# A change to a kernel

A Trainium2 kernel in raw Bass. Each change is traced through the code before it is run; then its result is given, and at the end why.

## The inputs

The reference program's inputs, by name, type and shape:

~~~text
L0_attn_x: float32 [1, 1024, 256]
L0_attn_wq: float32 [256, 256]
L0_attn_wk: float32 [256, 256]
L0_attn_wv: float32 [256, 256]
L0_attn_wo: float32 [256, 256]
L0_ffn_gate_weight: float32 [64, 256]
L0_ffn_w_gate: float32 [64, 256, 96]
L0_ffn_w_up: float32 [64, 256, 96]
L0_ffn_w_down: float32 [64, 96, 256]
~~~

## The kernel

This version passes the check below. Parts that the changes do not touch are left out, as marked.

~~~python
import math
from contextlib import ExitStack
import concourse.bass as bass
from concourse import mybir
F32 = mybir.dt.float32
F32R = mybir.dt.float32r
BF16 = mybir.dt.bfloat16
I32 = mybir.dt.int32
U32 = mybir.dt.uint32
ALU = mybir.AluOpType
ACT = mybir.ActivationFunctionType
AX = mybir.AxisListType
P = 128
N = 1024
D = 256
NT = N // P
DC = D // P
H = 16
DK = D // H
HG = 4
G = H // HG
VW = 32
E = 64
K = 8
I = 96
ROW = 320
EXP, DEST, WGT = D, D + K, D + 2 * K
LROW = D + 3 * K
# ... lines 29 to 33 left out
PAIRS = N * K
# ... lines 35 to 41 left out
NB = 2 * EG
# ... lines 43 to 45 left out
BOUNDED = "the tables are made with first slots clamped to PAIRS and experts to E - 1"
B_BANKS, PV_BANKS, A_BANKS = (0, 1, 2), (3, 4), (5, 6, 7)
T_BANKS, GU_BANKS, DOWN_BANKS, LATE_A_BANKS = (0, 1), (2, 3), (4, 5), (6, 7)
HALF = N // 2
CT = NT // 2
# ... lines 51 to 56 stand in the diff
CHOOSE_STEP, RANK_STEP, WEIGHT_STEP, SCATTER_STEP = 1, 9, 10, 11
SORT_STEP = 12
# ... lines 59 to 65 stand in the diff
HEAD_ROWS = 4 * DK
MAX_ROWS = HEAD_ROWS + 2
SLOTS = 3
def spares_until(q):
    return sum(SPARE_TILES[:max(q, 0)])
# ... lines 71 to 75 left out
def key_tiles(c):
    return list(range((c + 1) * CT))
B_STEPS = [(g, c, kt) for g, c in BLOCKS for kt in key_tiles(c)]
def first_step(m):
    return B_STEPS.index(BLOCKS[m] + (0,))
def last_step(m):
    return first_step(m) + len(key_tiles(BLOCKS[m][1])) - 1
def queries(s):
    g, c, kt = B_STEPS[s]
    return max(kt * P - c * HALF, 0), HALF
def on_diagonal(s):
    g, c, kt = B_STEPS[s]
    return kt >= c * CT
def attention_order():
    stream = []
    for m, (g, c) in enumerate(BLOCKS):
        units = [("max", g, i, j, u) for i in range(c * CT, (c + 1) * CT) for j in range(HG)
                 for u in range(len(a_units(i)))]
        lag = 0 if m == 1 else NEG_LAG
        if m:
            units.insert(lag, ("neg",) + BLOCKS[m - 1])
        stream += units
    stream.append(("neg",) + BLOCKS[-1])
    order, taken = [], 0
    def ahead(count):
        nonlocal taken
        while stream and (taken < count or stream[0][0] == "neg"):
            order.append(stream.pop(0))
            taken += order[-1][0] == "max"
    def others(s):
        here = []
        if CHOOSE_STEP <= s < CHOOSE_STEP + NT:
            here.append(("choose", s - CHOOSE_STEP))
        if s == RANK_STEP:
            here += [("total",), ("ranks",)]
        if s == SORT_STEP:
            here += [("sort", 0), ("sort", 1), ("sorted",)]
        if s == WEIGHT_STEP:
            here.append(("weights",))
        if s in TILE_STEPS:
            n = TILE_STEPS.index(s)
            here.append(("tiles", n) if n < 5 else ("table",))
        here += [("post", m) for m in range(EARLY_BLOCKS - 1) if last_step(m) + LAG + 1 == s]
        here += [("sum", SUM_STEPS.index(s))] if s in SUM_STEPS else []
        here += [("post", EARLY_BLOCKS - 1)] if s == LATE_POST_STEP else []
        here += [("post", EARLY_BLOCKS)] if s == POST_STEP else []
        if OUT_STEP <= s < OUT_STEP + 2:
# ... lines 123 to 128 stand in the diff
            extra = others(s)
            if s < end:
# ... lines 131 to 136 stand in the diff
                    if j % 2 == 1 or s == end - 1:
                        order.extend(extra[:1])
                        extra = extra[1:]
                order.extend(extra)
            else:
                order.append(("pv", s - LAG))
                order.extend(extra)
    middle = first_step(EARLY_BLOCKS)
    late = stream.index(("max", G - 1, 0, 0, 0))
    stream, late_stream = stream[:late], stream[late:]
    stream.append(late_stream.pop(late_stream.index(("neg",) + BLOCKS[EARLY_BLOCKS - 1])))
    steps(0, middle)
    assert not stream
# ... lines 150 to 163 stand in the diff
    order += [("T", "spare", i) for i in range(SPARE_TILES[0])]
    for n in range(E + DOWN_LAG):
        q, j = divmod(n, EG)
        if n < E:
            order.append(("GU", n))
        if n + 2 < E:
            order.append(("T", "tile", n + 2))
        if j == 2:
            order += [("T", "spare", i) for i in range(spares_until(q + 1), spares_until(q + 2))]
        if n < E:
            order.append(("hidden", n))
            order += late_stream[:1]
            late_stream = late_stream[1:]
        if n >= DOWN_LAG:
            order.append(("D", "tile", n - DOWN_LAG))
        if j == 1 and q:
            order += [("D", "spare", i) for i in range(spares_until(q - 1), spares_until(q))]
    assert not late_stream
    order.append(("leftovers",))
    return order
def wait_turn(eng, semaphore, value):
    if not isinstance(value, int) or value > 0:
        eng.wait_ge(semaphore, value)
def build(nc, x, cos, sin, w_in, w_out, w_gu, w_down, out):
    ctx = ExitStack()
    with ctx:
        def sb(name, shape, dt=F32):
            return ctx.enter_context(nc.sbuf_tensor(name, shape, dt))
        def sem(name):
            return ctx.enter_context(nc.semaphore(name))
# ... lines 194 to 196 left out
        qk_parts = dram("qk_parts", [2 * D, 2, N])
        slots = dram("slots", [PAIRS + CAP, ROW])
        y_all = dram("y_all", [PAIRS + (NB + 2) * P, D])
        x_sb = sb("x_sb", [P, NT, D])
        rows = sb("rows", [P, NT, ROW])
        w_out_sb = sb("w_out_sb", [P, DC, D])
        ident = sb("ident", [P, P])
# ... lines 204 to 210 left out
        zero = sb("zero", [P, ROW])
# ... lines 212 to 218 left out
        qz = [sb("qz0", [P, 2, HG, HALF], F32R)]
        kz = [sb("kz0", [P, 2, HG, HALF], F32R)]
        second = ExitStack()
        qz.append(second.enter_context(nc.sbuf_tensor("qz1", [P, 2, HG, HALF], F32R)))
        kz.append(second.enter_context(nc.sbuf_tensor("kz1", [P, 2, HG, HALF], F32R)))
        second.close()
        ring = [sb("tile_bufs", [P, 2 * 2 * HG * HALF])]
        mx = sb("mx", [P, 2, 2, HG, CT])
        mx_low = sb("mx_low", [P, 2, HG, CT])
        neg_hi = sb("neg_hi", [HG * CT, 2, 2, P], F32R)
        neg_lo = sb("neg_lo", [HG * CT, 2, 2, P], F32R)
        probs = sb("probs", [P, P_SLOTS, HG, HALF])
        att_raw = sb("att_raw", [P, 2, HALF])
        rec = sb("rec", [P, 4, HG])
        att = sb("att", [P, NT, D])
# ... lines 234 to 284 left out
        attT = rows[:, :, :].rearrange("p t r -> p (t r)")[:, 0:DC * N].rearrange("p (c n) -> p c n", c=DC)
# ... lines 286 to 296 left out
        is_exp = sb("is_exp", [P, 3, EG + 2, K])
# ... lines 298 to 302 left out
        xg_more = sb("xg_more", [P, 1, LROW])
        front = ExitStack()
        def front_sb(name, shape, dt=F32):
            return front.enter_context(nc.sbuf_tensor(name, shape, dt))
# ... lines 307 to 309 left out
        xnT = front_sb("xnT", [P, DC, N])
# ... lines 311 to 315 left out
        qz.append(third.enter_context(nc.sbuf_tensor("qz2", [P, 2, HG, HALF], F32R)))
        kz.append(third.enter_context(nc.sbuf_tensor("kz2", [P, 2, HG, HALF], F32R)))
        third.close()
        ring.append(sb("tile_bufs_b", [P, 2 * 2 * HG * HALF]))
# ... lines 320 to 322 left out
        def spare_rows(i):
            q, s = SPARES[i]
            return xg_more[:, 0, :] if s else xg[q % RING][:, EG, :]
        def row_loads(q):
            return 16 * sum(EG * (1 + SPARE_TILES[r]) for r in range(q % RING, q + 1, RING))
        def weight_loads(q):
            return 16 * EG * (q // RING + 1)
        y_in = [region(ring[t // EG], t % EG * K * D, K, D) for t in range(NT)]
        ps = ctx.enter_context(nc.psum_tensor("ps", [P, 8, 512], F32))
# ... lines 332 to 338 left out
        s_zero = sem("zeros_ready")
        s_blank = [sem(f"spare_rows_zeroed{b}") for b in range(SLOTS)]
# ... lines 341 to 349 left out
        s_projv = sem("v_projected")
        s_vlog = sem("v_and_logits_out")
        s_rope = sem("rope_products")
        s_rot = sem("qk_rotated")
# ... lines 354 to 360 stand in the diff
        s_mx = sem("maxima_ready")
        s_neg = sem("negmax_ready")
        s_negd = [[sem(f"negmax_placed{b}{c}") for c in range(2)] for b in range(SLOTS)]
        s_bp = sem("scores_made")
        s_be = sem("probs_ready")
        s_pv = sem("pv_done")
        s_acc = sem("att_out")
        s_att = sem("att_normalised")
# ... lines 369 to 390 left out
        s_wr = [sem(f"tile_written{u}") for u in range(NB)]
        s_wrx = [sem(f"spare_written{u}") for u in range(2)]
        s_yl = [sem(f"results_loaded{t}") for t in range(NT)]
        s_sum = sem("results_summed")
# ... lines 395 to 416 stand in the diff
        d_no = {unit: n for n, unit in enumerate(d_order)}
        TILES = len(t_order)
        assert TILES == len(d_order) == E + len(SPARES)
        def of_quad(numbers, q):
            if q < 0:
                return 0
            return 1 + max([numbers["tile", n] for n in range(EG * q, EG * (q + 1))]
                           + [numbers["spare", i] for i in range(spares_until(q), spares_until(q + 1))])
# ... lines 425 to 432 stand in the diff
            xv = x.rearrange("(t p) d -> t p d", p=P)
            w_in_rows = w_in.rearrange("(c p) n -> p c n", p=P)
            for t in range(NT):
                sp.dma_start(x_sb[:, t, :], xv[t]).then_inc(s_x[t], 16)
# ... lines 437 to 439 left out
            sp.dma_start(w_out_sb[:, :, :], w_out.rearrange("(c p) n -> p c n", p=P)).then_inc(s_w, 16)
            def clear_max_rows(b):
                sp.dma_start(qz[b][HEAD_ROWS:MAX_ROWS].bitcast(F32).rearrange("p c h (a n) -> p (c h a) n", n=2 * P),
                             zero[HEAD_ROWS:MAX_ROWS, 0:2 * P].rearrange("p (a n) -> p a n", a=1)
                             .to_broadcast([2, HG * CT, 2 * P])).then_inc(s_clear[b], 16)
            def set_ones(b):
                sp.wait_ge(s_blank[b], 2)
                sp.dma_start(kz[b][HEAD_ROWS:MAX_ROWS].bitcast(F32).rearrange("p c h (a n) -> p (c h a) n", n=P),
                             ones[HEAD_ROWS:MAX_ROWS, :].rearrange("p (a n) -> p a n", a=1)
                             .to_broadcast([2, HG * NT, P])).then_inc(s_clear[b], 16)
# ... lines 450 to 461 stand in the diff
                for r, step, src in ((0, 1, parts), (32, 2, parts[:, 1:2]), (33, 2, parts[:, 0:1])):
                    sp.dma_start(kz[g % SLOTS][r:r // 32 * 32 + 32:step, c, :, :].bitcast(F32),
                                 src.rearrange("(j f) w n -> (f w) j n", j=HG)).then_inc(s_staged[g % SLOTS][c], 16)
            def stage_q(g, c):
                f, n = g * HG * DK, slice(c * HALF, (c + 1) * HALF)
                for r in (0, 32):
                    sp.dma_start(qz[g % SLOTS][r:r + 2 * DK, c, :, :].bitcast(F32),
                                 qk_parts[f:f + HG * DK, :, n].rearrange("(j f) w n -> (f w) j n", j=HG),
# ... lines 470 to 473 left out
            def place_negmax(g, c):
                sp.wait_ge(s_neg, BLOCKS.index((g, c)) + 1)
                sp.wait_ge(s_clear[g % SLOTS], 16 * (1 + g // SLOTS))
                for r, src in ((HEAD_ROWS, neg_hi), (HEAD_ROWS + 1, neg_lo)):
# ... lines 478 to 493 stand in the diff
            stage(2, 0)
            place_negmax(1, 0)
            stage(1, 1)
            stage(2, 1)
            place_negmax(2, 0)
            zero_spare_slots()
            place_negmax(0, 1)
            place_negmax(1, 1)
            sp.wait_ge(s_bp, HG * (last_step(BLOCKS.index((0, 1))) + 1))
# ... lines 503 to 505 left out
            place_negmax(2, 1)
# ... lines 507 to 539 left out
            sp.wait_ge(s_bp, HG * (last_step(BLOCKS.index((1, 1))) + 1))
# ... lines 541 to 543 left out
            sp.wait_ge(s_scat, 16 * NT * K)
            for q in range(2):
                load_rows(q, quad_values(q))
            sp.wait_ge(s_bp, HG * (last_step(BLOCKS.index((2, 1))) + 1))
            for q in range(2, QUADS):
                load_quad(q)
                if q == NEGMAX_QUADS[0]:
                    place_negmax(3, 0)
            place_negmax(3, 1)
# ... lines 553 to 576 left out
            for u in range(NB):
                done = 16 * (E // NB)
                sp.wait_ge(s_wr[u], more * 16 + done if u < EG else done)
            for u in range(2):
                sp.wait_ge(s_wrx[u], 16 * len(SPARES[u::2]))
# ... lines 582 to 588 stand in the diff
        def _(pool):
            chained = [0]
            def link(ins):
                chained[0] += 1
                ins.then_inc(s_pchain, 1)
                pool.wait_ge(s_pchain, chained[0])
            link(pool.memset(ident[:, :], 0.0))
            pool.affine_select(out=ident[:, :], in_=ident[:, :], compare_op=ALU.not_equal, fill=1.0, base=0,
                               pattern=[[-1, P]], channel_multiplier=1).then_inc(s_ident, 1)
            pool.memset(zero[:, :], 0.0).then_inc(s_zero, 1)
            pool.memset(ones[:, :], 1.0).then_inc(s_zero, 1)
            link(pool.memset(minus_half[:, :], -0.5))
            pool.memset(rows[:, :, LROW:ROW], 0.0).then_inc(s_zero, 1)
            for lo, hi in zip(LN_BATCHES, LN_BATCHES[1:]):
# ... lines 603 to 610 stand in the diff
                    pool.affine_select(out=ident_b[:, :], in_=ident_b[:, :], compare_op=ALU.not_equal, fill=1.0, base=0,
                                       pattern=[[-1, P]], channel_multiplier=1).then_inc(s_const, 1)
                    pool.memset(ones_b[:, :], 1.0).then_inc(s_const, 1)
                    pool.memset(zero_b[:, :], 0.0).then_inc(s_const, 1)
# ... lines 615 to 622 left out
                if n == 3:
                    link(pool.memset(mask_qk[:, :], 0.0))
                    pool.affine_select(out=mask_qk[:, :], in_=mask_qk[:, :], compare_op=ALU.is_ge, fill=MASKED,
                                       base=HALF - P, pattern=[[-1, HALF]], channel_multiplier=1).then_inc(s_const, 1)
                if n == 4:
                    pool.iota(rows[:, :, DEST:DEST + K], [[K * P, NT], [1, K]], base=0, channel_multiplier=K,
# ... lines 629 to 636 left out
                if n == 6:
# ... lines 638 to 640 left out
                    wide = EG * sum(n > 0 for n in SPARE_TILES)
# ... lines 642 to 646 left out
            for t in range(NT):
# ... lines 648 to 650 left out
                pool.tensor_tensor(qk_rot[:, t % 2, :], rope_c[:, t % 2, :], rope_s[:, t % 2, :],
                                   ALU.add).then_inc(s_rot, 1)
# ... lines 653 to 655 left out
            for b in range(1, SLOTS):
# ... lines 657 to 659 left out
                for tile in (qz, kz):
                    link(pool.memset(tile[b][HEAD_ROWS:P].bitcast(F32), 0.0))
                    pool.sem_inc(s_blank[b], 1)
# ... lines 663 to 665 left out
            pairs = [(t, k) for t in range(NT) for k in range(K)]
            pool.wait_ge(s_route, 1)
            pool.wait_ge(s_zero, 3)
# ... lines 669 to 692 left out
            def left(s):
                for j in range(EG):
                    pool.wait_ge(s_meta, s + QUADS + 1)
                    pool.wait_ge(s_y, s * EG + TILES + j + 1)
                    pool.sem_inc(s_turn, 1)
                    pool.indirect_dma_start(y_all[:, :], bass.IndirectOffsetOnAxis(ap=dst_left[:, j:j + 1], axis=0),
                                            y_sb[:, j, :], None).then_inc(s_wr[j], 16)
            with pool.If(more >= 1):
                left(0)
                with pool.If(more >= 2):
                    with pool.Fori(1, LEFT_QUADS) as s:
                        with pool.If(s < more):
# ... lines 705 to 715 stand in the diff
                               ps[:, t % 2, 0:DC * P].rearrange("p (c n) -> p c n", n=P), ACT.Copy).then_inc(s_xTe, 1)
            def v_out(t):
                act.wait_ge(s_projv, t + 1)
                act.activation(v_aug[:, t, :, 0:DK], ps[:, t % 2, 0:D].rearrange("p (h c) -> p h c", c=DK), ACT.Copy)
                act.activation(logits[:, t, :], ps[:, t % 2, D:D + E], ACT.Copy).then_inc(s_vlog, 1)
            def hi_out(t):
                act.wait_ge(s_qkT, t + 1)
                act.activation(part_hi[:, :, t * P:(t + 1) * P], ps[:, 6 + t % 2, :].rearrange("p (b n) -> p b n", n=P),
                               ACT.Copy).then_inc(s_hi, 1)
# ... lines 725 to 735 left out
            def exps(s, j):
# ... lines 737 to 741 left out
                act.activation(probs[:, s % P_SLOTS, j, lo:hi], ps[:, B_BANKS[n % len(B_BANKS)], lo:hi],
                               ACT.Exp, scale=DK ** -0.5).then_inc(s_be, 1)
            def att_out(m):
                act.wait_ge(s_pv, last_step(m) + 1)
                if m >= 2:
                    act.wait_ge(s_ap, a_no[("post", m - 2)] + 1)
                act.activation(att_raw[:, m % 2, :], ps[:, PV_BANKS[m % 2], :], ACT.Copy).then_inc(s_acc, 1)
            def blocks(first, end):
                for s in range(first, end + LAG):
# ... lines 751 to 756 left out
                    for m in range(len(BLOCKS)):
# ... lines 758 to 760 left out
            def tanh(n, b, width):
                act.wait_ge(s_gu, n + 1)
                wait_turn(act, s_sg, n - 1)
                act.activation(th[:, b, 0:width], ps[0:I, GU_BANKS[b], 0:width], ACT.Tanh, scale=0.5).then_inc(s_th, 1)
            def result(number, b, y, weight, s_written, written):
                act.wait_ge(s_dn, number + 1)
                wait_turn(act, s_written, 16 * written)
                act.activation(y, ps[:, DOWN_BANKS[b], 0:D], ACT.Copy, scale=weight).then_inc(s_y, 1)
# ... lines 769 to 777 left out
            def rows_out(number, b, n, xT):
                act.wait_ge(s_T, number + 1)
                wait_turn(act, s_gu, n - 3)
                act.activation(xT, ps[:, T_BANKS[b], 0:DC * P].rearrange("p (c n) -> p c n", c=DC),
                               ACT.Copy).then_inc(s_Te, 1)
# ... lines 783 to 786 left out
            def spare_rows_out(i):
# ... lines 788 to 791 left out
                act.activation(xgT[:, q % 2, :, :, P + s * XT:P + (s + 1) * XT],
                               ps[:, T_BANKS[number % 2], 0:DC * P].rearrange("p (c j n) -> p j c n", c=DC, j=EG),
                               ACT.Copy).then_inc(s_Te, 1)
# ... lines 795 to 814 left out
                elif unit[0] == "D" and unit[1] == "tile":
# ... lines 816 to 836 left out
        def _(pe):
            def x_transpose(t):
# ... lines 839 to 841 left out
                for c in range(DC):
                    last = pe.transpose(ps[:, t % 2, c * P:(c + 1) * P], rows[:, t, c * P:(c + 1) * P], ident[:, :])
                last.then_inc(s_xT, 1)
            def project(t):
# ... lines 846 to 848 left out
                for c in range(DC):
                    last = pe.matmul(ps[:, 2 + t % 2, 0:2 * D], xnT[:, c, t * P:(t + 1) * P],
                                     w_in_sb[:, c, 0:2 * D], start=(c == 0), stop=(c == DC - 1))
                last.then_inc(s_proj, 1)
            def project_v(t):
# ... lines 854 to 857 left out
                for c in range(DC):
                    last = pe.matmul(ps[:, t % 2, 0:WIN - 2 * D], xnT[:, c, t * P:(t + 1) * P],
                                     w_in_sb[:, c, 2 * D:WIN], start=(c == 0), stop=(c == DC - 1))
                last.then_inc(s_projv, 1)
            def qk_transpose(t):
# ... lines 863 to 865 left out
                for b in range(4):
                    last = pe.transpose(ps[:, 6 + t % 2, b * P:(b + 1) * P], qk_rot[:, t % 2, b * P:(b + 1) * P],
                                        ident[:, :])
# ... lines 869 to 875 left out
                project(t)
                if t >= 1:
                    qk_transpose(t - 1)
            pe.wait_ge(s_w, 32)
# ... lines 880 to 886 stand in the diff
            def a_free(unit):
                if a_before[a_no[unit]] >= 0:
                    pe.wait_ge(s_ad, a_before[a_no[unit]] + 1)
                return a_bank(unit)
            def max_scores(g, i, j, u):
                lo, width = a_units(i)[u]
                if (i % CT, j, u) == (0, 0, 0):
                    pe.wait_ge(s_staged[g % SLOTS][i // CT], 16 * STAGE_DMAS * (g // SLOTS + 1))
                    pe.wait_ge(s_blank[g % SLOTS], 2)
                    pe.wait_ge(s_clear[g % SLOTS], 16 * (1 + g // SLOTS))
                bank = a_free(("max", g, i, j, u))
                pe.matmul(bank[:, 0:width], head_rows(qz, g, j, i, P), kz[g % SLOTS][0:P, lo // HALF, j, 0:width],
                          start=True, stop=True).then_inc(s_ap, 1)
            def neg_transpose(g, c):
                bank = a_free(("neg", g, c))
                if c == 1:
                    pe.wait_ge(s_mx, g + 1)
                else:
                    pe.wait_ge(s_ad, a_no[("max", g, CT - 1, HG - 1, 0)] + 1)
                pe.transpose(bank[0:HG * CT, 0:P], mx[:, g % 2, c, :, :].rearrange("p h i -> p (h i)"),
                             ident[:, :]).then_inc(s_ap, 1)
            def total():
                bank = a_free(("total",))
                pe.wait_ge(s_chosen, 1)
                for t in range(NT):
                    last = pe.matmul(bank[:, 0:E], ones_b[:, :], chosen[:, t, :], start=(t == 0), stop=(t == NT - 1))
                for t in range(NT):
                    last = pe.matmul(bank[0:E, E:E + 1], chosen[:, t, :], ones_b[:, 0:1], start=(t == 0), stop=(t == NT - 1))
                last.then_inc(s_ap, 1)
            def sorted_columns():
                bank = a_free(("sorted",))
                pe.wait_ge(s_sorted, 1)
                pe.matmul(bank[:, 0:3 * E], ones[0:E, :], by_rank[:, :, :].rearrange("p a b -> p (a b)"),
                          start=True, stop=True).then_inc(s_ap, 1)
            def ranks():
                bank = a_free(("ranks",))
                for t in range(NT):
                    for r in range(t + 1):
                        last = pe.matmul(bank[:, t * E:(t + 1) * E], before_b[:, :] if r == t else ones_b[:, :],
                                         chosen[:, r, :], start=(r == 0), stop=(r == t))
                last.then_inc(s_ap, 1)
            def scores(s, j):
# ... lines 929 to 935 left out
                if n >= len(B_BANKS):
                    pe.wait_ge(s_be, n - len(B_BANKS) + 1)
                bank = ps[:, B_BANKS[n % len(B_BANKS)], :]
                last = pe.matmul(bank[:, lo:hi], head_rows(kz, g, j, kt, P), qz[g % SLOTS][0:P, c, j, lo:hi],
                                 start=True, stop=True, skip_group_check=True)
                if on_diagonal(s):
                    last = pe.matmul(bank[:, lo:lo + P], ident_b[:, :], mask_kq[:, :], start=False, stop=True,
                                     skip_group_check=True)
                last.then_inc(s_bp, 1)
            def pv(s):
                g, c, kt = B_STEPS[s]
                m = BLOCKS.index((g, c))
                lo, hi = queries(s)
                pe.wait_ge(s_be, HG * (s + 1))
                if kt == 0 and m >= 2:
                    pe.wait_ge(s_acc, m - 1)
                for j in range(HG):
                    last = pe.matmul(ps[VW * j:VW * (j + 1), PV_BANKS[m % 2], lo:hi], v_aug[:, kt, g * HG + j, :],
                                     probs[:, s % P_SLOTS, j, lo:hi], start=(kt == 0), stop=True, skip_group_check=True)
                last.then_inc(s_pv, 1)
            def post(m):
                if m == EARLY_BLOCKS - 1:
                    pe.wait_ge(s_y, pe_more * EG + TILES)
                bank = a_free(("post", m))
                pe.wait_ge(s_acc, m + 1)
                for t in range(CT):
                    last = pe.transpose(bank[:, t * P:(t + 1) * P], att_raw[:, m % 2, t * P:(t + 1) * P], ident[:, :])
                last.then_inc(s_ap, 1)
            def spread_columns():
                bank = a_free(("table",))
                pe.wait_ge(s_spread, 1)
                pe.matmul(bank[:, 0:3 * P], ones[:, :], spread[:, :, :].rearrange("p a b -> p (a b)"),
                          start=True, stop=True).then_inc(s_ap, 1)
            def att_transpose(t):
                bank = a_free(("att", t))
                pe.wait_ge(s_att, BLOCKS.index((G - 1, t // CT)) + 1)
                for c in range(DC):
                    last = pe.transpose(bank[:, c * P:(c + 1) * P], att[:, t, c * P:(c + 1) * P], ident[:, :])
                last.then_inc(s_ap, 1)
            def out_project(t):
                bank = a_free(("out", t))
                pe.wait_ge(s_ad, a_no[("att", t)] + 1)
                for c in range(DC):
# ... lines 979 to 984 stand in the diff
                    last = pe.transpose(ps[:, T_BANKS[b], c * P:(c + 1) * P], rows_[:, c * P:(c + 1) * P], ident[:, :])
                last.then_inc(s_T, 1)
            def gate_up(n, b, ready, w_of, xT, width):
                pe.wait_ge(s_Te, ready)
                wait_turn(pe, s_h, n - 1)
                for w in range(2):
                    for c in range(DC):
                        last = pe.matmul(ps[0:I, GU_BANKS[b], w * CAP:w * CAP + width],
# ... lines 993 to 995 left out
            def down(number, n, u, b, w_of):
                pe.wait_ge(s_h, n + 1)
                wait_turn(pe, s_y, number - 1)
                pe.matmul(ps[:, DOWN_BANKS[b], 0:D], hh[:, u, 0:P], w_of[0:I, DC * 2 * I:W_ROW],
# ... lines 1000 to 1011 left out
            def tile_down(kind, n):
                number = d_no[kind, n]
                if number == 0:
                    pe.wait_ge(s_acc, EARLY_BLOCKS)
                    pe.wait_ge(s_ad, early_units)
# ... lines 1017 to 1023 left out
                for j in range(EG):
                    last = pe.matmul(ps[j * XT:(j + 1) * XT, DOWN_BANKS[number % 2], 0:D],
                                     hh[:, (EG * q + j) % NB, P + s * XT:P + (s + 1) * XT],
                                     w_all[q % RING][0:I, j, DC * 2 * I:W_ROW], start=True, stop=True,
                                     skip_group_check=True)
# ... lines 1029 to 1039 left out
            def left(s):
# ... lines 1041 to 1045 left out
                pe.wait_ge(s_wd[b], s * (16 * EG) + weight_loads(QUADS))
                for j in range(EG):
                    gate_up(s * EG + E + j, j % 2, s * EG + TILES + j + 1, w_all[b][:, j, :], xgT[:, 0, j], P)
                    if j:
                        down(s * EG + TILES + j - 1, s * EG + E + j - 1, j - 1, (TILES + j - 1) % 2, w_all[b][:, j - 1, :])
# ... lines 1051 to 1057 stand in the diff
                    pe_more = leftovers()
                if kind in make:
                    make[kind](*what)
        @block.vector
        def _(dve):
            chained = [0]
            def link(ins):
                chained[0] += 1
                ins.then_inc(s_vchain, 1)
                dve.wait_ge(s_vchain, chained[0])
            dve.memset(kz[0][HEAD_ROWS:P].bitcast(F32), 0.0).then_inc(s_blank[0], 1)
            def measure(t):
                dve.wait_ge(s_x[t], 16)
                link(dve.bn_stats(stats[:, t, :], x_sb[:, t, :]))
                link(dve.bn_aggr(moments[:, t, :], stats[:, t, :]))
                dve.tensor_scalar(var_eps[:, t:t + 1], moments[:, t, 1:2], EPS, None, ALU.add).then_inc(s_var, 1)
            def normalise(t):
                dve.wait_ge(s_rstd, sum(t >= border for border in LN_BATCHES))
                dve.tensor_scalar(rows[:, t, 0:D], x_sb[:, t, :], moments[:, t, 0:1], rstd[:, t:t + 1],
                                  ALU.subtract, ALU.mult).then_inc(s_xn, 1)
            def rotate(t):
# ... lines 1079 to 1082 left out
                qk = ps[:, 2 + t % 2, :].rearrange("p (h c) -> p h c", c=DK)
                def table(tab):
                    return tab[:, t, :].rearrange("p (a c) -> p a c", a=1).to_broadcast([P, heads, DK])
                dve.tensor_tensor(rope_c[:, t % 2, :].rearrange("p (h c) -> p h c", c=DK), qk, table(cos_sb),
                                  ALU.mult).then_inc(s_rope, 1)
                for odd in range(2):
                    dve.tensor_tensor(rope_s[:, t % 2, :].rearrange("p (h c) -> p h c", c=DK)[:, :, odd::2],
                                      qk[:, :, 1 - odd::2], table(sin_sb)[:, :, odd::2], ALU.mult).then_inc(s_rope, 1)
            def lo_out(t):
                dve.wait_ge(s_hi, t + 1)
                n = slice(t * P, (t + 1) * P)
                dve.tensor_tensor(part_lo[:, :, n], ps[:, 6 + t % 2, :].rearrange("p (b n) -> p b n", n=P),
# ... lines 1095 to 1128 left out
            def use_total():
                unit = ("total",)
                dve.wait_ge(s_ap, a_no[unit] + 1)
                dve.tensor_copy(cnt_col[:, :], a_bank(unit)[0:E, E:E + 1])
                link(dve.tensor_copy(cnt[:, :], a_bank(unit)[:, 0:E]))
                dve.sem_inc(s_ad, 1)
                link(dve.tensor_tensor_scan(end_e[:, :], ones[:, 0:E], cnt[:, :], 0.0, ALU.mult, ALU.add))
                link(dve.tensor_tensor(base_e[:, :], end_e[:, :], cnt[:, :], ALU.subtract))
            def use_ranks():
                unit = ("ranks",)
                dve.wait_ge(s_ap, a_no[unit] + 1)
# ... lines 1140 to 1142 left out
                dve.sem_inc(s_ad, 1)
# ... lines 1144 to 1147 left out
                dve.tensor_scalar(slot_i[:, :, :], slot_f[:, :, :], -1.0, None, ALU.add).then_inc(s_sloti, 1)
# ... lines 1149 to 1169 left out
            def use_sorted():
                unit = ("sorted",)
                dve.wait_ge(s_ap, a_no[unit] + 1)
                link(dve.tensor_copy(pos[:, :, :], a_bank(unit)[:, 0:3 * E].rearrange("p (a e) -> p a e", a=3)))
                dve.sem_inc(s_ad, 1)
# ... lines 1175 to 1216 left out
            def tile_experts():
                link(dve.tensor_tensor(hot[:, :], is_le[:, 0, :], is_le[:, 1, :], ALU.subtract))
                for a, values in enumerate((exp_pos, shift_e[:, :], end_pos[:, :])):
                    last = dve.tensor_tensor_reduce(junk_e[:, a, :], hot[:, :], values, 1.0, 0.0, ALU.mult, ALU.add,
                                                    col[:, a:a + 1])
                link(last)
            def tile_columns():
                link(dve.scalar_tensor_tensor(col[:, 4:5], part[:, 0:1], float(P), col[:, 1:2], ALU.mult, ALU.add))
                link(dve.tensor_scalar(col[:, 4:5], col[:, 4:5], float(PAIRS), None, ALU.min))
                link(dve.tensor_tensor(col[:, 5:6], col[:, 2:3], col[:, 4:5], ALU.subtract))
                for a, c in enumerate((4, 0, 5)):
                    last = dve.tensor_scalar(spread[:, a, :], ident[:, :], col[:, c:c + 1], None, ALU.mult)
                last.then_inc(s_spread, 1)
            def tables():
                dve.wait_ge(s_ap, a_no[("table",)] + 1)
                bank = a_bank(("table",))
                dve.tensor_copy(left_row[0:1, 0::2], bank[0:1, 0:LEFTS])
                dve.tensor_copy(left_row[0:1, 1::2], bank[0:1, P:P + LEFTS])
                dve.tensor_copy(left_exp[:, :], bank[:, P:P + LEFTS])
                dve.scalar_tensor_tensor(left_out[:, :].rearrange("p (s j) -> p s j", j=EG),
                                         bank[:, 2 * P:2 * P + LEFTS].rearrange("p (s j) -> p s j", j=EG), part[:, 0:1],
                                         trash[:, 0:1, 0:EG].to_broadcast([P, LEFT_QUADS, EG]),
                                         ALU.is_le, ALU.mult).then_inc(s_table, 1)
                dve.wait_ge(s_table, 2)
                dve.sem_inc(s_ad, 1)
            def use_max(g, i, j, u):
                unit = ("max", g, i, j, u)
                lo, width = a_units(i)[u]
                bank = a_bank(unit)[:, 0:width]
                dve.wait_ge(s_ap, a_no[unit] + 1)
                if lo + width == (i + 1) * P:
                    dve.tensor_tensor_reduce(bank, bank, mask_qk[:, HALF - width:HALF], 1.0, TAKEN, ALU.add, ALU.max,
                                             mx[:, g % 2, i // CT, j, i % CT:i % CT + 1]).then_inc(s_ad, 1)
                else:
                    dve.reduce_max(mx_low[:, g % 2, j, i % CT:i % CT + 1], bank, AX.X).then_inc(s_ad, 1)
                if (i, j, u) == (NT - 1, HG - 1, len(a_units(i)) - 1):
                    dve.wait_ge(s_ad, a_no[unit] + 1)
                    dve.tensor_tensor(mx[:, g % 2, 1, :, :], mx[:, g % 2, 1, :, :], mx_low[:, g % 2, :, :],
                                      ALU.max).then_inc(s_mx, 1)
            def use_neg(g, c):
                unit = ("neg", g, c)
                dve.wait_ge(s_ap, a_no[unit] + 1)
                bank = a_bank(unit)[0:HG * CT, 0:P]
                link(dve.tensor_scalar(neg_hi[:, g % 2, c, :], bank, -1.0, None, ALU.mult))
                dve.scalar_tensor_tensor(neg_lo[:, g % 2, c, :], bank, -1.0, neg_hi[:, g % 2, c, :].bitcast(F32),
                                         ALU.mult, ALU.subtract).then_inc(s_neg, 1)
                dve.wait_ge(s_neg, BLOCKS.index((g, c)) + 1)
                dve.sem_inc(s_ad, 1)
            def use_post(m):
                g, q = BLOCKS[m]
                unit = ("post", m)
                dve.wait_ge(s_ap, a_no[unit] + 1)
                bank = a_bank(unit).rearrange("p (t h c) -> p t h c", h=HG, c=VW)
                link(dve.reciprocal(rec[:, :, :].rearrange("p t (h a) -> p t h a", a=1), bank[:, :, :, DK:DK + 1]))
                dve.tensor_tensor(
                    att[:, CT * q:CT * q + CT, g * HG * DK:(g + 1) * HG * DK].rearrange("p t (h c) -> p t h c", c=DK),
                    bank[:, :, :, 0:DK],
                    rec[:, :, :].rearrange("p t (h a) -> p t h a", a=1).to_broadcast([P, CT, HG, DK]),
                    ALU.mult).then_inc(s_att, 1)
                dve.wait_ge(s_att, m + 1)
                dve.sem_inc(s_ad, 1)
            def use_att(t):
                unit = ("att", t)
                if t == 0:
                    dve.wait_ge(s_scat, 16 * NT * K)
                dve.wait_ge(s_ap, a_no[unit] + 1)
                dve.tensor_copy(attT[:, :, t * P:(t + 1) * P],
                                a_bank(unit)[:, 0:DC * P].rearrange("p (c n) -> p c n", c=DC)).then_inc(s_ad, 1)
            def use_out(t):
                unit = ("out", t)
# ... lines 1287 to 1292 stand in the diff
            def chained_meta(ins):
                chain[0] += 1
                ins.then_inc(s_mchain, 1)
            def destinations(rows_of, first, count, exp, k):
                here = slice(first, first + count)
                if k == 0:
                    chained_meta(dve.tensor_tensor(is_exp[:, 0, here, :], rows_of[:, :, EXP:EXP + K],
                                                   exp.rearrange("p (j a) -> p j a", a=1).to_broadcast([P, count, K]),
                                                   ALU.is_equal))
                if k == 1:
                    chained_meta(dve.tensor_tensor(is_exp[:, 1, here, :], is_exp[:, 0, here, :], rows_of[:, :, DEST:DEST + K],
                                                   ALU.mult))
                    chained_meta(dve.tensor_tensor(is_exp[:, 2, here, :], is_exp[:, 0, here, :], rows_of[:, :, WGT:WGT + K],
                                                   ALU.mult))
            def meta(q, k):
# ... lines 1308 to 1311 left out
                if k < 2:
                    near = min(count, EG + 1)
                    destinations(xg[b][:, 0:near, :], 0, near, main_exp[:, q, 0:near], k)
                    if count > near:
                        destinations(xg_more[:, :, :], near, 1, main_exp[:, q, near:count], k)
                if k == 2:
                    if q >= RING:
                        dve.wait_ge(s_y, of_quad(d_no, q - RING))
                    chained_meta(dve.tensor_reduce(dst_f[:, 0:count], is_exp[:, 1, 0:count, :], AX.X, ALU.add))
                    chained_meta(dve.tensor_reduce(w_slot[:, b, 0:count], is_exp[:, 2, 0:count, :], AX.X, ALU.add))
# ... lines 1322 to 1329 left out
            def hidden(n, u, b, last_down, width):
                dve.wait_ge(s_th, n + 1)
                dve.scalar_tensor_tensor(sg[:, b, 0:width], th[:, b, 0:width], 1.0, ps[0:I, GU_BANKS[b], 0:width],
                                         ALU.add, ALU.mult).then_inc(s_sg, 1)
                dve.wait_ge(s_sg, n + 1)
                wait_turn(dve, s_dn, last_down)
                dve.tensor_tensor(hh[:, u, 0:width], sg[:, b, 0:width], ps[0:I, GU_BANKS[b], CAP:CAP + width],
# ... lines 1337 to 1353 left out
            def leftovers():
# ... lines 1355 to 1357 left out
                def left(s):
# ... lines 1359 to 1366 left out
                    chained_meta(dve.tensor_reduce(w_left[:, :], is_exp[:, 2, 0:EG, :], AX.X, ALU.add))
                    chained_meta(dve.tensor_reduce(dst_f[:, 0:EG], is_exp[:, 1, 0:EG, :], AX.X, ALU.add))
# ... lines 1369 to 1375 left out
                with dve.If(more >= 1):
                    left(0)
                    with dve.If(more >= 2):
                        with dve.Fori(1, LEFT_QUADS) as s:
                            with dve.If(s < more):
# ... lines 1381 to 1390 stand in the diff
                    use[kind](*what)
def kernel(**inputs):
    import numpy as np
    import concourse.bacc as bacc
# ... lines 1395 to 1397 left out
    ang = (np.arange(N, dtype=f32)[:, None] * inv).astype(f32)
# ... lines 1399 to 1406 left out
    arrays = {
        "x": a["L0_attn_x"].reshape(N, D), "cos": by_tile(cos), "sin": by_tile(sin), "w_in": w_in,
# ... lines 1409 to 1413 left out
    out = nc.dram_tensor("out", (N, D), F32, kind="ExternalOutput").ap()
    build(nc, *args, out)
    r = run_bass_kernel_spmd(nc, [arrays], core_ids=[0])
    return r.results[0]["out"].reshape(1, N, D)
~~~

## The check

Each version is built for the chip and then run in the instruction-level simulator with its race detector on. The run must end, and the outputs must be finite and agree with the reference within bounds. A version can fail by a data race, a semaphore race, a deadlock, NaN or inf, wrong values, a read of memory that it has not written, or a refusal by the build. The simulator fills memory that was never written with NaN and refuses most reads of bytes that still belong to an earlier tile.

## Change 1, to the kernel above

~~~diff
--- before.py
+++ after.py
@@ -51,6 +51,7 @@
 BLOCKS = ((0, 0), (1, 0), (2, 0), (0, 1), (1, 1), (2, 1), (3, 0), (3, 1))
 AHEAD = 24
 NEG_LAG = 2
+EARLY_V = 4
 LAG = 2
 DOWN_LAG = 2
 P_SLOTS = 4
@@ -59,7 +60,7 @@
 SCATTER_UNITS = 84
 TILE_STEPS = (16, 18, 20, 21, 22, 24)
 EARLY_BLOCKS = 6
-SUM_STEPS = (38, 39, 41, 43, 45, 46, 47)
+SUM_STEPS = (40, 42, 43, 45, 46, 47, 48, 49)
 NEGMAX_QUADS = (10,)
 LATE_POST_STEP, POST_STEP, OUT_STEP = 38, 43, 45
 STAGE_DMAS = 5
@@ -123,6 +124,10 @@
             here += [("att", t) for t in range(2 * (s - OUT_STEP), 2 * (s - OUT_STEP) + 2)]
         if OUT_STEP < s <= OUT_STEP + 2:
             here += [("out", t) for t in range(2 * (s - OUT_STEP - 1), 2 * (s - OUT_STEP - 1) + 2)]
+        if s == OUT_STEP + 2:
+            here.append(("att_first",))
+        if s == OUT_STEP + 3:
+            here += [("pre", t) for t in range(CT, NT)]
         return here
     def steps(first, end):
         for s in range(first, end + LAG):
@@ -131,6 +136,9 @@
                 for j in range(HG):
                     n = s * HG + j
                     ahead(AHEAD + n + min(max(n - 32, 0) // 1, 16))
+                    if n == 0:
+                        for t in range(EARLY_V, NT):
+                            order.insert(3 * (t - EARLY_V) + 2, ("v", t))
                     order.append(("b", s, j))
                     if j == 1 and s >= first + LAG:
                         order.append(("pv", s - LAG))
@@ -150,14 +158,7 @@
     order += expert_order(late_stream)
     steps(middle, len(B_STEPS))
     m = len(BLOCKS) - 1
-    order.append(("post", m))
-    for t in range(CT, NT):
-        order.append(("att", t))
-        if t == CT:
-            order += [("sum", u) for u in range(len(SUM_STEPS), NT)]
-        else:
-            order.append(("out", t - 1))
-    order.append(("out", NT - 1))
+    order += [("post", m), ("att_second",)] + [("last", t) for t in range(CT, NT)]
     return order
 def expert_order(late_stream):
     order = [("begin",), ("T", "tile", 0), ("T", "tile", 1)]
@@ -354,7 +355,7 @@
         s_qkT = sem("qk_transposed")
         s_hi = sem("hi_ready")
         s_lo = sem("lo_ready")
-        s_parts = [sem(f"parts_stored{b}") for b in range(2)]
+        s_parts = [sem(f"parts_stored{n}") for n in ("_of_first_group", "", "_of_second_half")]
         s_staged = [[sem(f"heads_staged{b}{c}") for c in range(2)] for b in range(SLOTS)]
         s_ap = sem("a_unit_made")
         s_ad = sem("a_unit_used")
@@ -395,22 +396,27 @@
         s_xy = sem("residual_added")
         s_sorted = sem("ranks_spread")
         s_turn = sem("tile_may_be_written")
+        s_last = sem("last_tiles_projected")
+        s_added = sem("last_tiles_added")
         s_out = sem("stored")
         CONSTS = 14
         order = attention_order()
-        a_order = [unit for unit in order if unit[0] in ("max", "neg", "total", "ranks", "sorted", "table", "post", "att", "out")]
+        a_order = [unit for unit in order if unit[0] in ("max", "neg", "total", "ranks", "sorted", "table", "post", "att", "out",
+                                                         "att_first", "att_second")]
         a_no = {unit: n for n, unit in enumerate(a_order)}
         first_expert, last_expert = order.index(("begin",)), order.index(("leftovers",))
         early_units = sum(unit in a_no for unit in order[:first_expert])
         late_units = early_units + sum(unit in a_no for unit in order[first_expert:last_expert])
+        fixed = {("post", len(BLOCKS) - 1): B_BANKS[0], ("att_second",): B_BANKS[1]}
         a_banks, a_before, a_last = [], [], {}
         for n in range(len(a_order)):
             banks = LATE_A_BANKS if early_units <= n < late_units else A_BANKS
-            a_banks.append(banks[n % len(banks)])
+            a_banks.append(fixed.get(a_order[n], banks[n % len(banks)]))
             a_before.append(a_last.get(a_banks[n], -1))
             a_last[a_banks[n]] = n
         def a_bank(unit):
             return ps[:, a_banks[a_no[unit]], :]
+        out_banks = [a_banks[a_no["out", t]] for t in (CT - 2, CT - 1)]
         t_order = [unit[1:] for unit in order if unit[0] == "T"]
         d_order = [unit[1:] for unit in order if unit[0] == "D"]
         t_no = {unit: n for n, unit in enumerate(t_order)}
@@ -425,8 +431,9 @@
         def head_rows(tile, g, j, tile_no, rows_):
             c, t = divmod(tile_no, CT)
             return tile[g % SLOTS][0:rows_, c, j, t * P:(t + 1) * P]
-        def y_sum(t):
-            return y_in[t - 1][:, 0, :] if t else xg_more[:, 0, 0:D]
+        assert [a_no["att_first",] - a_no["out", t] for t in (CT - 2, CT - 1)] == [2, 1]
+        def last_out(t):
+            return ps[:, out_banks[(t - CT) // 2], (t - CT) % 2 * D:((t - CT) % 2 + 1) * D]
         block = ctx.enter_context(nc.Block())
         @block.sync
         def _(sp):
@@ -450,12 +457,12 @@
             def zero_spare_slots():
                 for r in range(0, CAP, XT):
                     sp.dma_start(slots[PAIRS + r:PAIRS + r + XT, :], zero[0:XT, :]).then_inc(s_zeroed, 16)
-            def store_parts(c):
+            def store_parts(c, p0, p1, b0, step, done):
                 n = slice(c * HALF, (c + 1) * HALF)
                 for w, (tile, ready) in enumerate(((part_hi, s_hi), (part_lo, s_lo))):
                     sp.wait_ge(ready, (c + 1) * CT)
-                    sp.dma_start(qk_parts[:, w, n].rearrange("(b p) n -> p b n", p=P),
-                                 tile[:, :, n].bitcast(F32)).then_inc(s_parts[c], 16)
+                    sp.dma_start(qk_parts[:, w, n].rearrange("(b p) n -> p b n", p=P)[p0:p1, b0::step],
+                                 tile[p0:p1, b0::step, n].bitcast(F32)).then_inc(done, 16)
             def stage_k(g, c):
                 f, n = D + g * HG * DK, slice(c * HALF, (c + 1) * HALF)
                 parts = qk_parts[f:f + HG * DK, :, n]
@@ -478,16 +485,19 @@
                     sp.dma_start(qz[g % SLOTS][r:r + 1, c, :, :].bitcast(F32).rearrange("o h (i q) -> o (h i) q", q=P),
                                  src[:, g % 2, c, :].bitcast(F32)).then_inc(s_negd[g % SLOTS][c], 16)
             sp.wait_ge(s_zero, 2)
-            store_parts(0)
+            store_parts(0, 0, HEAD_ROWS, 0, 2, s_parts[0])
             sp.wait_ge(s_parts[0], 32)
             stage(0, 0)
             set_ones(0)
+            store_parts(0, HEAD_ROWS, P, 0, 2, s_parts[1])
+            store_parts(0, 0, P, 1, 2, s_parts[1])
+            sp.wait_ge(s_parts[1], 64)
             stage(1, 0)
+            store_parts(1, 0, P, 0, 1, s_parts[2])
             set_ones(1)
-            store_parts(1)
-            sp.wait_ge(s_parts[1], 32)
+            place_negmax(0, 0)
+            sp.wait_ge(s_parts[2], 32)
             stage(0, 1)
-            place_negmax(0, 0)
             sp.wait_ge(s_vlog, NT)
             sp.wait_ge(s_rot, NT)
             set_ones(2)
@@ -582,7 +592,10 @@
             for t in range(NT):
                 sp.dma_start(y_in[t], y_all[0:PAIRS, :].rearrange("(t p k) d -> t p k d", p=P, k=K)[t]).then_inc(s_yl[t], 16)
             for t in range(NT):
-                sp.wait_ge(s_ad, a_no[("out", t)] + 1)
+                if t < CT:
+                    sp.wait_ge(s_ad, a_no[("out", t)] + 1)
+                else:
+                    sp.wait_ge(s_added, t - CT + 1)
                 sp.dma_start(out.rearrange("(t p) d -> t p d", p=P)[t], x_sb[:, t, :]).then_inc(s_out, 16)
             sp.wait_ge(s_out, 16 * NT)
         @block.gpsimd
@@ -603,8 +616,6 @@
                 pool.wait_ge(s_var, hi)
                 pool.tensor_tensor(rstd[:, lo:hi], var_eps[:, lo:hi], minus_half[:, lo:hi], ALU.pow).then_inc(s_rstd, 1)
             pool.wait_ge(s_rstd, len(LN_BATCHES) - 1)
-            link(pool.memset(qz[0][HEAD_ROWS:P].bitcast(F32), 0.0))
-            pool.sem_inc(s_blank[0], 1)
             def constants(n):
                 if n == 0:
                     link(pool.memset(ident_b[:, :], 0.0))
@@ -705,11 +716,15 @@
                             left(s)
             for t in range(NT):
                 pool.wait_ge(s_sum, t + 1)
-                pool.tensor_tensor(x_sb[:, t, :], x_sb[:, t, :], y_sum(t), ALU.add).then_inc(s_xy, 1)
+                pool.tensor_tensor(x_sb[:, t, :], x_sb[:, t, :], y_in[t][:, 0, :], ALU.add).then_inc(s_xy, 1)
         @block.scalar
         def _(act):
             act.dma_start(cos_sb[:, :, :], cos).then_inc(s_rope_tab, 16)
             act.dma_start(sin_sb[:, :, :], sin).then_inc(s_rope_tab, 16)
+            act.wait_ge(s_zero, 1)
+            act.activation(qz[0][HEAD_ROWS:P].rearrange("p c h n -> p (c h n)"),
+                           zero[HEAD_ROWS:P, 0:1].to_broadcast([P - HEAD_ROWS, 2 * HG * HALF]),
+                           ACT.Copy).then_inc(s_blank[0], 1)
             def xT_out(t):
                 act.wait_ge(s_xT, t + 1)
                 act.activation(xnT[:, :, t * P:(t + 1) * P],
@@ -880,7 +895,7 @@
             project_v(0)
             project_v(1)
             qk_transpose(NT - 1)
-            for t in range(2, NT):
+            for t in range(2, EARLY_V):
                 project_v(t)
             pe.wait_ge(s_const, CONSTS)
             pe.wait_ge(s_lo, NT)
@@ -979,6 +994,25 @@
                     last = pe.matmul(bank[:, 0:D], attT[:, c, t * P:(t + 1) * P], w_out_sb[:, c, :],
                                      start=(c == 0), stop=(c == DC - 1))
                 last.then_inc(s_ap, 1)
+            def att_transpose_first():
+                bank = a_free(("att_first",))
+                for t in range(CT, NT):
+                    last = pe.transpose(bank[:, (t - CT) * P:(t - CT + 1) * P], att[:, t, 0:P], ident[:, :])
+                last.then_inc(s_ap, 1)
+            def project_first(t):
+                pe.wait_ge(s_ad, a_no[("att_first",)] + 1)
+                pe.matmul(last_out(t), attT[:, 0, t * P:(t + 1) * P], w_out_sb[:, 0, :], start=True, stop=False,
+                          skip_group_check=True)
+            def att_transpose_second():
+                bank = a_free(("att_second",))
+                pe.wait_ge(s_att, len(BLOCKS))
+                for t in range(CT, NT):
+                    last = pe.transpose(bank[:, (t - CT) * P:(t - CT + 1) * P], att[:, t, P:2 * P], ident[:, :])
+                last.then_inc(s_ap, 1)
+            def project_second(t):
+                pe.wait_ge(s_ad, a_no[("att_second",)] + 1)
+                pe.matmul(last_out(t), attT[:, 1, t * P:(t + 1) * P], w_out_sb[:, 1, :], start=False, stop=True,
+                          skip_group_check=True).then_inc(s_last, 1)
             def transpose_rows(number, b, rows_):
                 wait_turn(pe, s_Te, number - 1)
                 for c in range(DC):
@@ -1051,7 +1085,8 @@
                 j = EG - 1
                 down(s * EG + TILES + j, s * EG + E + j, j, (TILES + j) % 2, w_all[b][:, j, :])
             make = {"max": max_scores, "neg": neg_transpose, "total": total, "ranks": ranks, "post": post,
-                    "table": spread_columns, "att": att_transpose, "out": out_project, "b": scores, "pv": pv,
+                    "table": spread_columns, "att": att_transpose, "out": out_project, "att_first": att_transpose_first,
+                    "pre": project_first, "att_second": att_transpose_second, "last": project_second, "b": scores, "pv": pv, "v": project_v,
                     "sorted": sorted_columns, "T": tile_transpose, "GU": tile_gate_up, "D": tile_down}
             for kind, *what in order:
                 if kind == "leftovers":
@@ -1287,6 +1322,14 @@
                 dve.wait_ge(s_ap, a_no[unit] + 1)
                 dve.wait_ge(s_xy, t + 1)
                 dve.tensor_tensor(x_sb[:, t, :], a_bank(unit)[:, 0:D], x_sb[:, t, :], ALU.add).then_inc(s_ad, 1)
+            def use_att_half(c):
+                unit = ("att_second",) if c else ("att_first",)
+                dve.wait_ge(s_ap, a_no[unit] + 1)
+                dve.tensor_copy(attT[:, c, HALF:N], a_bank(unit)).then_inc(s_ad, 1)
+            def add_last(t):
+                dve.wait_ge(s_last, t - CT + 1)
+                dve.wait_ge(s_xy, t + 1)
+                dve.tensor_tensor(x_sb[:, t, :], last_out(t), x_sb[:, t, :], ALU.add).then_inc(s_added, 1)
             def tiles(n):
                 (main_tables, tile_counts, tile_ranges, tile_experts, tile_columns)[n]()
             chain = [0]
@@ -1381,10 +1424,12 @@
                                 left(s)
             def add_results(t):
                 dve.wait_ge(s_yl[t], 16)
-                wait_turn(dve, s_sum, t)
-                dve.tensor_reduce(y_sum(t), y_in[t].rearrange("p k d -> p d k"), AX.X, ALU.add).then_inc(s_sum, 1)
+                for half in (K // 2, K // 4):
+                    link(dve.tensor_tensor(y_in[t][:, 0:half, :], y_in[t][:, 0:half, :], y_in[t][:, half:2 * half, :], ALU.add))
+                dve.tensor_tensor(y_in[t][:, 0, :], y_in[t][:, 0, :], y_in[t][:, 1, :], ALU.add).then_inc(s_sum, 1)
             use = {"choose": choose, "total": use_total, "ranks": use_ranks, "weights": weights, "tiles": tiles,
-                   "att": use_att, "out": use_out, "table": tables, "max": use_max, "neg": use_neg, "post": use_post,
+                   "att": use_att, "out": use_out, "att_first": lambda: use_att_half(0),
+                   "att_second": lambda: use_att_half(1), "last": add_last, "table": tables, "max": use_max, "neg": use_neg, "post": use_post,
                    "hidden": tile_hidden, "leftovers": leftovers, "sum": add_results, "sort": sort, "sorted": use_sorted}
             for kind, *what in order:
                 if kind in use:
~~~

### Trace

1. The hunks, in order.
 - `EARLY_V = 4`: new constant.
 - `SUM_STEPS`: eight steps instead of seven.
 - `others`: adds units `att_first` (step 47) and `pre` (step 48).
 - `steps`: inserts four `("v", t)` units.
 - Tail of the order: `post 7`, `att_second`, `last 4..7`.
 - `s_parts`: three semaphores.
 - New `s_last` and `s_added`; `fixed` places two units in banks 0 and 1; `out_banks` is new.
 - `y_sum` gone; `last_out(t)` gives half a PSUM bank.
 - `store_parts`: split into partition and block pieces, and SP reordered.
 - Final stores wait on `s_added` for t >= 4.
 - Pool memset of `qz[0]` replaced by an ACT write.
 - Pool adds `y_in[t][:, 0, :]`.
 - PE: `project_v` cut to t < 4, four new functions.
 - DVE: two new functions, and `add_results` becomes a tree of adds.

2. Step numbers. Blocks with c = 0 have 4 key tiles and those with c = 1 have 8, so `B_STEPS` runs 0..11, 12..19, 20..27, 28..35, 36..39, 40..47. `middle` is 36, and `steps(36, 48)` runs s up to 49. The eight entries of `SUM_STEPS` (40..49) all fall inside, giving sums 0..7. Step 45 gives att 0, 1; step 46 gives att 2, 3 and out 0, 1; step 47 gives out 2, 3 then `att_first`; step 48 gives pre 4..7. The assertion `== [2, 1]` holds.

3. Are the `v` insertions at valid places? At n = 0, `ahead(24)` has queued 16 maxima of block 0, `neg 0,0` and 8 more maxima. Indices 2, 5, 8, 11 lie among the first eight maxima, which need only `stage(0, 0)` and `set_ones(0)` from SP. "v" is not a unit of `a_order`, so the numbering is unchanged. SP waits for `s_vlog` only after those stages, so no cycle shows. The waits inside `project_v`, the ACT order of `v_out` against `hi_out`, and the first waits of `scores` are left out.

4. SP's earlier `place_negmax(0, 0)`: it waits `s_neg >= 1`, which needs `neg 0,0`, which needs 16 maxima of group 0, half 0. `stage(0, 0)` and `set_ones(0)` are already issued. `stage(1, 0)` and `set_ones(1)` also precede it. Nothing it waits for depends on `stage(0, 1)`.

5. Do the split stores cover what is staged? Group 0 uses q features 0..63 and k features 256..319, which are blocks 0 and 2, partitions 0..63: exactly `store_parts(0, 0, HEAD_ROWS, 0, 2, ...)`. Two DMAs give 32. The next two calls give four DMAs, 64, and cover partitions 64..127 of blocks 0 and 2 and all of blocks 1 and 3. Each wait equals the full total of its own semaphore, so no partial count can pass it.

6. The ACT zeroing of `qz[0]`: 64 partitions from 64, free size 2 * 4 * 512 = 4096, a broadcast read of `zero` after `s_zero >= 1`, which Pool's memset of `zero` signals first. DVE and ACT each add one to `s_blank[0]`, and every printed wait asks for 2. SBUF output of 4096 elements is within the Trainium skill's ScalarE limit. This closes.

7. `add_results`: y_in has 8 entries. Linked adds fold 8 to 4 and 4 to 2, and the last makes one row and signals `s_sum`. Each output coincides exactly with its first input. Pool reads `y_in[t][:, 0, :]` after `s_sum >= t + 1`. Closed.

8. Fixed banks: `post 7` goes to bank 0 and `att_second` to bank 1, previously score banks. `a_free` adds no wait there, but `post` waits `s_acc >= 8`, which ACT increments in order after all exps have read those banks. `att_second` follows on PE and waits `s_att >= 8`. `att_first` reads columns 0..127 of `att`, groups 0 and 1, and `att_transpose(0)` on PE already waited `s_att >= 7`. Closed.

9. Are the banks under `last_out` free? `pre` waits `s_ad >= a_no[att_first] + 1`. DVE has by then consumed out 2 and out 3. With `a_no` consecutive, those two banks and that of `att_first` are three different ones. No later rotating unit takes them.

10. What do the four `pre` matmuls leave? `last_out(4)` is columns 0..255 of `out_banks[0]`, `last_out(5)` columns 256..511 of the same bank; 6 and 7 split `out_banks[1]` likewise. Each runs `start=True, stop=False, skip_group_check=True` over 128 partitions. The Trainium skill's PSUM page states that a start matmul clears the written bits of the whole 2 KiB bank in the quadrants it writes, not only of its own columns. So:
 - pre 4: clears the bank's bits, writes columns 0..255, sets their bits.
 - pre 5: clears the whole bank's bits, including 0..255; writes 256..511 and sets those.
 - pre 6 and pre 7: the same in the other bank.

11. The second halves: last 4 uses `start=False` on columns 0..255, whose bits are clear, so it overwrites instead of adding. The partial product from `attT[:, 0]` and `w_out_sb[:, 0, :]` is lost. last 5 finds its bits set and adds properly. last 6 overwrites, last 7 adds. Does anything between restore the bits? Only pv 47, post 7 and att_second run on PE in between, all in other banks. `skip_group_check=True` leaves the open groups unreported at that call.

12. Does the same mix occur in `pv`? There the four starts go to `VW * j`, four different 32-partition quadrants, so they do not clear each other. In `ranks` each column group finishes before the next starts. Neither excuses step 10: here two groups are open at once in the same bank and quadrants.

13. Consequence: `add_last(4)` and `add_last(6)` add to `x_sb` only the contribution of attention features 128..255. Rows 512..639 and 768..895 of the output lack the first 128 features' projection. The values are finite but far off.

14. A second question on the same bank: `add_last(4)` waits `s_last >= 1` and reads columns 0..255, while PE may still be writing last 5 into columns 256..511. Nothing printed makes last 5 wait for DVE. By the Trainium skill's PSUM page, disjoint columns of one bank still collide when two engines access them together. This depends on timing, and the bytes are disjoint.

15. Weighing. The cleared bits lose half of two tiles' projection on every schedule, and no wait can alter that. The bank overlap is possible and would show as a conflict if the accesses coincide; it ranks second. The forecast is that the run ends and the outputs disagree with the reference.

Verdict before the run: it gives wrong values (chance of passing: 5 in 100).

### Result

The version failed with a data race.

~~~text
PsumBankConflict: PSUM bank conflict (core 0): DVE READ(ps) and the earlier PE WRITE(ps) both use PSUM bank 6, partitions 0-31, and nothing orders them: the earlier instruction is PE instruction #1410 and engine DVE is only synchronized with PE instructions through #1409.
Prior Instruction I-6897 :  PE Matmult wait:S[a_unit_used]>=222 out=[dt.float32@ps_set+3328:[[4096, 128], [1, 256]]] in=[dt.float32@w_out_sb_set+256:[[512, 128], [1, 256]], dt.float32@rows_set+1664:[[2560, 128], [1, 128]]] start_tensor_calc=False stop_tensor_calc=True tile_size=(128, 128) tile_position=(0, 0)  update:S[last_tiles_projected]++1
Current Instruction I-8498 : DVE TensorTensor wait:S[residual_added]>=5 out=[dt.float32@x_sb_set+1024:[[2048, 128], [1, 256]]] in=[dt.float32@ps_set+3072:[[4096, 128], [1, 256]], dt.float32@x_sb_set+1024:[[2048, 128], [1, 256]]] op=AluOpType.add  update:S[last_tiles_added]++1
~~~

## Trying a fix

Step 14 found it: `add_last(4)` reads bank 6 at ps+3072 after counting one `s_last`, PE #1409, while last 5, PE #1410, writes ps+3328. DVE must count both tiles of a bank. Steps 10 and 11 add the cleared bits; only the even `pre` may start.

~~~diff
--- before.py
+++ after.py
@@ -1002,5 +1002,5 @@
             def project_first(t):
                 pe.wait_ge(s_ad, a_no[("att_first",)] + 1)
-                pe.matmul(last_out(t), attT[:, 0, t * P:(t + 1) * P], w_out_sb[:, 0, :], start=True, stop=False,
+                pe.matmul(last_out(t), attT[:, 0, t * P:(t + 1) * P], w_out_sb[:, 0, :], start=(t % 2 == 0), stop=False,
                           skip_group_check=True)
             def att_transpose_second():
@@ -1328,5 +1328,5 @@
                 dve.tensor_copy(attT[:, c, HALF:N], a_bank(unit)).then_inc(s_ad, 1)
             def add_last(t):
-                dve.wait_ge(s_last, t - CT + 1)
+                dve.wait_ge(s_last, (t - CT) // 2 * 2 + 2)
                 dve.wait_ge(s_xy, t + 1)
                 dve.tensor_tensor(x_sb[:, t, :], last_out(t), x_sb[:, t, :], ALU.add).then_inc(s_added, 1)
~~~

The waits become 2, 2, 4, 4, so each DVE read follows both PE writes to its bank, and PE needs no `s_added`, so no cycle arises. `pre` 4 and 6 clear their whole bank; 5 and 7 overwrite clear columns and leave their neighbours' bits set, so all four last matmuls add. The remaining risk is another fault in the new tail or in left-out lines that the early stop hid. Chance of passing: 88 in 100.

The patched version passed the check.

The run confirms that the patched version, which was not run on a chip, is ordered and gives right values in the simulator. The new wait cures the bank conflict. It gives up the overlap of `add_last(4)` with `last` 5 and of `add_last(6)` with `last` 7; the packed halves stay. The `start=(t % 2 == 0)` hunk rests on the rule of step 10: no run tested it alone, so the run does not prove its need.

## Why change 1 failed

The deciding rule is that two engines on one bank and quadrant need an order between them even at disjoint columns; the Trainium skill's PSUM page states it. Before the change each `out` unit had a bank to itself, `use_out` waited for that unit's last matmul, and `a_free` kept PE out of the bank until DVE had used it. `s_xy` brings no order with PE's second matmul.

A run on a chip would go wrong if the accesses overlap: that page reports a hardware error and wrong reads (not run here).

The trace in hindsight. Step 15 went wrong: "The bank overlap is possible and would show as a conflict if the accesses coincide; it ranks second." Step 14 had the exact pair and noted that "Nothing printed makes last 5 wait for DVE". Its later sentence, "This depends on timing", holds for a collision on a chip, but not for the check; step 15 then assumed that the check needs an actual coincidence. Its forecast that "the run ends and the outputs disagree with the reference", and with it the verdict, did not come about. The race detector asks whether an ordering exists, and the check lists a data race as a failure. The missing order is met during the run, before outputs are compared.

Steps 10 to 13 still follow from the PSUM page. No wrong value was observed, since the failing run stopped first, and the patched version changed the start flags together with the wait. Step 9 checked the earlier users of the banks and the later rotating units, not the two engines during the tail.

To carry over. When two tiles are packed into column halves of one PSUM bank, on the same quadrants, check both that the reader of the first half is ordered against the matmul into the second, and that no `start=True` falls inside the other half's open group. With a race detector on, a pair of accesses by two engines to one bank and quadrant that nothing orders is to be forecast as a failure, ahead of wrong outputs.
